# A change to a kernel

A Trainium2 kernel in raw Bass. Each change is traced through the code before it is run; then its result is given, and at the end why.

## The inputs

From the reference program:

~~~python
kernel_name = 'mk_adaln_d1_jaxref_r2_a8e631'
~~~

The reference program's inputs, by name, type and shape:

~~~text
L0_attn_x: float32 [2, 4096, 512]
L0_attn_time_maa_x: float32 [512]
L0_attn_time_maa_wkvrg: float32 [5, 512]
L0_attn_tm_w1: float32 [512, 160]
L0_attn_tm_w2: float32 [5, 32, 512]
L0_attn_time_decay: float32 [512]
L0_attn_td_w1: float32 [512, 64]
L0_attn_td_w2: float32 [64, 512]
L0_attn_time_faaaa: float32 [16, 32]
L0_attn_Wr: float32 [512, 512]
L0_attn_Wk: float32 [512, 512]
L0_attn_Wv: float32 [512, 512]
L0_attn_Wg: float32 [512, 512]
L0_attn_Wo: float32 [512, 512]
L0_attn_ln_w: float32 [512]
L0_attn_ln_b: float32 [512]
L0_ffn_w_gate: float32 [1408, 512]
L0_ffn_w_up: float32 [1408, 512]
L0_ffn_w_down: float32 [512, 1408]
L0_c: float32 [2, 512]
L0_wmod: float32 [512, 3072]
~~~

## The kernel

This version passes the check below. Parts that the changes do not touch are left out, as marked.

~~~python
from contextlib import ExitStack
import math
import concourse.bass as bass
from concourse import mybir
import numpy as np
F32 = mybir.dt.float32
F32R = mybir.dt.float32r
U8 = mybir.dt.uint8
U32 = mybir.dt.uint32
ALU = mybir.AluOpType
ACT = mybir.ActivationFunctionType
AX_X = mybir.AxisListType.X
HEADS = [slice(r, r + 32) for r in range(0, 128, 32)]
E_MAX = 1e30
P = 128
B, T, C = 2, 4096, 512
H, K = 16, 32
G = C // P
HG = P // K
A_RANK, D_RANK = 32, 64
NMIX = 5
TC = 128
# ... lines 23 to 32 left out
I_FF = 1408
NB = 16
# ... lines 35 to 48 left out
    def __init__(self, ctx, nc, name, per, step=1):
        self.sem = ctx.enter_context(nc.semaphore(name))
        self.per, self.step = per, step
    def at(self, chunk, k=None):
        return chunk * (self.per * self.step) + (self.per if k is None else k) * self.step
def after(eng, signal, chunk, k=None):
    value = signal.at(chunk, k)
    if not isinstance(value, int) or value > 0:
        eng.wait_ge(signal.sem, value)
# ... lines 58 to 73 left out
def gate_of(dve, row, psum, above, below, step):
    n = 0
    for b in range(B):
        dve.tensor_scalar(above[:, b * C:(b + 1) * C], psum[b][:], 0.0, None, ALU.is_ge).then_inc(step, 1)
        dve.tensor_scalar(below[:, b * C:(b + 1) * C], psum[b][:], 0.0, None, ALU.is_lt).then_inc(step, 1)
    dve.wait_ge(step, 2 * B)
    for b in range(B):
        a, z = above[:, b * C:(b + 1) * C], below[:, b * C:(b + 1) * C]
        dve.scalar_tensor_tensor(a, psum[b][:], 0.25, a, ALU.max, ALU.mult).then_inc(step, 1)
        dve.scalar_tensor_tensor(z, psum[b][:], -0.25, z, ALU.min, ALU.mult).then_inc(step, 1)
    dve.wait_ge(step, 4 * B)
    dve.tensor_tensor(row[:].rearrange("p b n -> p (b n)"), above, below, ALU.add).then_inc(step, 1)
def attention(nc, x1, x, maa_x, maa, tm_w1, tm_w2, decay, td_w1, td_w2, faaaa, Wr, Wk, Wv, Wg, Wo,
              ln_w, ln_b, c_in, wmod, ident_in, diag_in, pick_in, ni=NI):
    with ExitStack() as ctx:
        ctx.enter_context(nc.allow_non_contiguous_dma(reason="per-channel columns, a few hundred bytes each"))
        def sb(name, shape, dt=F32):
            return ctx.enter_context(nc.sbuf_tensor(name, shape, dt))
        def sig(name, per, step=1):
            return Signal(ctx, nc, name, per, step)
# ... lines 94 to 111 left out
        neg_half = sb("neg_half", [P, B * H])
# ... lines 113 to 117 left out
        sx, xxx = sb("sx", [P, G, B, TC]), sb("xxx", [P, G, B, TC])
# ... lines 119 to 163 left out
        with nc.Block() as blk:
            @blk.sync
            def _(sp):
                def load(dst, src):
                    sp.dma_start(dst, src).then_inc(loaded, 16)
                    n_loads[0] += 1
                sp.dma_start(kvar[:, 0:2].rearrange("p a g b t -> p (a g b t)").rearrange("p (g n) -> p g n", g=G),
                             wmod[:, 0:C].rearrange("(g p) n -> p g n", p=P)).then_inc(mod_loaded, 16)
                sp.dma_start(kvar[:, 2:4].rearrange("p a g b t -> p (a g b t)").rearrange("p (g n) -> p g n", g=G),
                             wmod[:, C:2 * C].rearrange("(g p) n -> p g n", p=P)).then_inc(mod_loaded, 16)
                sp.dma_start(rcol_flat[:, 0:G * C].rearrange("p (g n) -> p g n", g=G),
                             wmod[:, 2 * C:3 * C].rearrange("(g p) n -> p g n", p=P)).then_inc(mod_loaded, 16)
# ... lines 176 to 205 left out
            def _(dve):
# ... lines 207 to 222 left out
                nc.vector.tensor_reduce(wv_mean, wv_heads, AX_X, ALU.add).then_inc(set_step, 1)
# ... lines 224 to 257 left out
        hT_done = sig("hT_done", 2)
# ... lines 259 to 319 left out
        def pe_scores(pe, c, n):
# ... lines 321 to 326 left out
            for g in range(G):
                X = (g * B + b) * Q + q
                for d in HEADS:
                    nc.tensor.matmul(sc[d, g * NS:(g + 1) * NS], kvar[d, 0, g, b, 32 * q:32 * q + 32], rcol[d, X, 0:M1], start=True, stop=True)
            for g in range(G):
                X = (g * B + b) * Q + q
# ... lines 333 to 342 left out
        def pe_y(pe, c, n):
# ... lines 344 to 350 left out
            for g in range(G):
                X = (g * B + b) * Q + q
# ... lines 353 to 439 left out
        def pe_body(pe, i, do_p, do_w, do_f, more, more2):
# ... lines 441 to 466 left out
            if more:
# ... lines 468 to 471 left out
        def act_hT(act, i):
            after(act, xnT_done, i, 1)
            after(act, xf_done_v, i - 1)
            after(act, xf_done_p, i - 1)
            if not isinstance(i, int) or i > 0:
                nc.scalar.activation(hT[:, :, :, 0:1], hT[:, :, :, TC:TC + 1], ACT.Copy).then_inc(hT_shift.sem, 1)
                after(act, hT_shift, i - 1)
            for b in range(B):
                after(act, xnT_done, i, b + 1)
                for g in range(G):
                    last = nc.scalar.activation(hT[:, g, b, 1:], XT[b][:, g * P:(g + 1) * P], ACT.Identity,
                                                bias=col_sa[:, g, b:b + 1], scale=col_ca[:, g, b:b + 1])
                last.then_inc(hT_done.sem, 1)
# ... lines 485 to 490 left out
        def act_stack(act, i):
# ... lines 492 to 494 left out
            for j in range(NMIX):
                f = ORDER[j]
                src = slice(A_RANK * (f % 4), A_RANK * (f % 4 + 1))
                for part in range(4):
                    last = nc.scalar.activation(m_stack[A_RANK * part:A_RANK * (part + 1), j, :], m_part[part % 2][src, f // 4, :], ACT.Copy)
                last.then_inc(m_stacked.sem, 1)
        def act_yT(act, c, b):
            after(act, y_done, c, 4 * b + 4)
            after(act, yS_done, c - 1)
            nc.scalar.activation(yT[:, :, b, :], YB[:].rearrange("p (g t) -> p g t", g=G), ACT.Copy).then_inc(yT_done.sem, 1)
# ... lines 505 to 508 left out
        def act_affine(act, c):
            after(act, yn_done, c)
            for g in range(G):
                last = nc.scalar.activation(yn[:, g], yn[:, g], ACT.Identity, bias=col_lnb[:, g:g + 1], scale=col_lnw[:, g:g + 1])
            last.then_inc(aff_done.sem, 1)
        def act_xn(act, i):
            after(act, nmr_done, i)
            after(act, der, i - 2)
            for b in range(B):
                last = nc.scalar.activation(xn[:, b], x_tok[:, b], ACT.Identity, bias=nmr[:, b:b + 1], scale=rstd[:, b:b + 1])
            last.then_inc(xn_done.sem, 1)
        def act_w(act, i):
# ... lines 521 to 524 left out
            nc.scalar.activation(flat4(wT), flat4(wexp), ACT.Exp, scale=-1.0).then_inc(w_done.sem, 1)
        def act_fg(act, i):
# ... lines 527 to 529 left out
            nc.scalar.activation(F4[:, :, 1:2], w4[:, :, 0:1], ACT.Copy)
            nc.scalar.activation(G4[:, :, 2:3], w4[:, :, 3:4], ACT.Copy).then_inc(fg_done.sem, 1)
        def act_k(act, i, h):
            after(act, proj_done, i, h + 1)
            nc.scalar.activation(kvar[:, 0, 2 * h:2 * h + 2].rearrange("p g b t -> p (g b t)"), PROJ[h][:], ACT.Copy).then_inc(k_done.sem, 1)
        def act_r(act, i, h):
            after(act, proj_done, i, 2 + h + 1)
            nc.scalar.activation(rT[:, 2 * h:2 * h + 2].rearrange("p g b t -> p (g b t)"), PROJ[h][:], ACT.Copy).then_inc(r_done.sem, 1)
            x0 = 2 * h * B * Q
            nc.scalar.activation(rcol[:, x0:x0 + 2 * B * Q, S1:S2].rearrange("p x (j e) -> p x j e", e=3),
                                 PROJ[h][:].rearrange("p (x j e) -> p x j e", j=8, e=4)[:, :, :, 1:4], ACT.Copy)
            for g in (2 * h, 2 * h + 1):
                x0 = g * B * Q
                last = nc.scalar.activation(rcol[:, x0:x0 + B * Q, 0:32], PROJ[h][:, (g % 2) * BT:(g % 2 + 1) * BT].rearrange("p (x t) -> p x t", t=32),
                                            ACT.Copy, scale=col_u[:, g:g + 1])
            last.then_inc(ru_done.sem, 1)
        def act_m1(act, i):
            after(act, der, i, 12)
            nc.scalar.activation(rcol[:, :, M1:M2].rearrange("p x (h t) -> p x h t", h=2), rp.rearrange("p x (h t) -> p x h t", h=2)[:, :, :, 4:16],
                                 ACT.Copy).then_inc(m1_done.sem, 1)
        kx = lambda a: kvar[:, a].rearrange("p g b t -> p (g b t)").rearrange("p (x t) -> p x t", t=32)
        def act_k32(act, i):
            after(act, derk, i, 2)
            after(act, kT_done, i - 1)
            nc.scalar.activation(kx(3)[:, :, 16:32], kx(2)[:, :, 16:32], ACT.Copy).then_inc(k32_done.sem, 1)
        def act_gu(act, i, h):
# ... lines 556 to 558 left out
            nc.scalar.activation(part(gate), SMALL[:], ACT.Tanh, scale=0.5)
            nc.scalar.activation(part(gu), SMALL[:], ACT.Copy).then_inc(gu_done.sem, 1)
        def act_body(act, i, do_p, do_w, do_f, more, more2):
# ... lines 562 to 569 left out
            if more:
# ... lines 571 to 580 left out
            if more:
                act_hT(act, i + 1)
# ... lines 583 to 590 left out
            if more:
                act_m(act, i + 1)
            if more:
# ... lines 594 to 596 left out
        def pool_rstd(pool, i):
            after(pool, mv_done, i)
            nc.gpsimd.tensor_tensor(rstd[:], ve[:], neg_half[:, 0:B], ALU.pow).then_inc(rstd_done.sem, 1)
            after(pool, rstd_done, i)
            nc.gpsimd.tensor_tensor(nmr[:], negmu[:], rstd[:], ALU.mult).then_inc(nmr_done.sem, 1)
        def pool_body(pool, i, do_p, do_w, do_f, more, more2):
            c, f = i - 1, i - 2
            def mixadd(j):
                after(pool, mixed, i, j + 1)
                nc.gpsimd.tensor_tensor(xf[:, j % NXF].rearrange("p g b t -> p (g b) t"), xf[:, j % NXF].rearrange("p g b t -> p (g b) t"),
                                        hT[:, :, :, 1:].rearrange("p g b t -> p (g b) t"), ALU.add).then_inc(xf_done_p.sem, 1)
            if do_p:
                mixadd(1)
                if more:
# ... lines 611 to 614 left out
            if do_w:
                after(pool, var_done, c)
                nc.gpsimd.tensor_tensor(yrs[:], yvar[:], neg_half[:], ALU.pow).then_inc(yrs_done.sem, 1)
        def dve_ln(dve, i):
# ... lines 619 to 628 left out
            nc.vector.tensor_scalar(ve[:], mv[:, :, 1], EPS, None, ALU.add).then_inc(mv_done.sem, 1)
        def dve_sx(dve, i):
            after(dve, hT_done, i)
            h0 = hT[:, :, :, 0:TC].rearrange("p g b t -> p (g b) t")
            h1 = hT[:, :, :, 1:].rearrange("p g b t -> p (g b) t")
            nc.vector.tensor_tensor(sx[:].rearrange("p g b t -> p (g b) t"), h0, h1, ALU.subtract).then_inc(sx_done.sem, 1)
            after(dve, sx_done, i)
            after(dve, w_done, i - 1)
            for g in range(G):
                last = nc.vector.scalar_tensor_tensor(xxx[:, g], sx[:, g], col_maax[:, g:g + 1], hT[:, g, :, 1:], ALU.mult, ALU.add)
            last.then_inc(xxx_done.sem, 1)
        def dve_m(dve, i):
            after(dve, mf_done, i)
            nc.vector.tensor_tensor(m_part[1][:, 0], m_full[:, 0], m_hi[:, 0], ALU.subtract)
            nc.vector.tensor_tensor(m_part[1][0:A_RANK, 1], m_full[0:A_RANK, 1], m_hi[0:A_RANK, 1], ALU.subtract).then_inc(m_done.sem, 1)
        def dve_mix(dve, i, j):
# ... lines 645 to 649 left out
            for g in range(G):
                last = nc.vector.scalar_tensor_tensor(xf[:, j % NXF, g], PROJ[g // 2][:, (g % 2) * BT:(g % 2 + 1) * BT].rearrange("p (b t) -> p b t", b=B),
                                                      col_maa[:, ORDER[j], g:g + 1], sx[:, g], ALU.add, ALU.mult)
            last.then_inc(mixed.sem, 1)
            if j == 0:
                after(dve, mixed, i, 1)
                nc.vector.tensor_tensor(xf[:, 0].rearrange("p g b t -> p (g b) t"), xf[:, 0].rearrange("p g b t -> p (g b) t"),
                                        hT[:, :, :, 1:].rearrange("p g b t -> p (g b) t"), ALU.add).then_inc(xf_done_v.sem, 1)
# ... lines 658 to 661 left out
        def dve_der_w(dve, i):
# ... lines 663 to 672 left out
            tt(T4[:].unsqueeze(2), G4[:, :, 0:1], w4[:, :, 0:1], ALU.mult).then_inc(der.sem, 1)
# ... lines 674 to 683 left out
            tt(T16[:].rearrange("p x e -> p (x e)").unsqueeze(2), ST[:, :, 0:1], t4[:, :, 0:1], ALU.mult).then_inc(der.sem, 1)
            after(dve, der, i, 10)
            tt(T32[:].unsqueeze(2), T16[:, :, 0:1], T16[:, :, 1:2], ALU.mult).then_inc(der.sem, 1)
        def dve_der_k(dve, i):
# ... lines 688 to 693 left out
            tt(kv[:, 2].rearrange("p (x e) -> p x e", e=4), kv[:, 1].rearrange("p (x e) -> p x e", e=4),
               ST[:].rearrange("p x e -> p (x e)").unsqueeze(2).to_broadcast([P, NX * 8, 4]), ALU.mult).then_inc(derk.sem, 1)
            after(dve, derk, i, 2)
            tt(kx(3)[:, :, 0:16], kx(2)[:, :, 0:16], T16[:, :, 1:2].to_broadcast([P, NX, 16]), ALU.mult).then_inc(derk.sem, 1)
        def dve_der_r(dve, i, more):
# ... lines 699 to 703 left out
            if more:
# ... lines 705 to 708 left out
            tt(rcol[:, :, S3:M1].unsqueeze(3), s2[:, :, :, 1:2], w5[:, :, :, 1:2], ALU.mult)
            t8 = T4[:].rearrange("p (x j) -> p x j", j=8)
            for h in range(2):
                last = tt(rcol[:, :, M2 + 8 * h:M2 + 8 * h + 8].rearrange("p x (j e) -> p x j e", e=4),
                          rp[:, :, 16 * h + 8:16 * h + 16].rearrange("p x (j e) -> p x j e", e=4),
                          t8[:, :, 4 * h + 1:4 * h + 3].unsqueeze(3).to_broadcast([P, NX, 2, 4]), ALU.mult)
            pt = PT[:].rearrange("p (x h) j -> p x h j", h=2)
            after(dve, y_done, i - 1)
            tt(r32[:, :, 0:16].rearrange("p x (j e) -> p x j e", e=4), rp[:, :, 0:16].rearrange("p x (j e) -> p x j e", e=4),
               pt[:, :, 0].unsqueeze(3).to_broadcast([P, NX, 4, 4]), ALU.mult)
            tt(rcol[:, :, X0:SEND].rearrange("p x (j e) -> p x j e", e=4), rp[:, :, 16:32].rearrange("p x (j e) -> p x j e", e=4),
               pt[:, :, 1].unsqueeze(3).to_broadcast([P, NX, 4, 4]), ALU.mult).then_inc(der.sem, 1)
            after(dve, der, i, 14)
            tt(rcol[:, :, M3:X0].rearrange("p x (h e) -> p x h e", e=4), rcol[:, :, M2:M3].rearrange("p x (h j e) -> p x h j e", j=2, e=4)[:, :, :, 1],
               T4[:].rearrange("p (x h j) -> p x h j", h=2, j=4)[:, :, :, 1].unsqueeze(3).to_broadcast([P, NX, 2, 4]), ALU.mult).then_inc(der.sem, 1)
            tt(r32[:, :, 16:32], rcol[:, :, X0:SEND], T16[:, :, 0:1].to_broadcast([P, NX, 16]), ALU.mult).then_inc(der.sem, 1)
# ... lines 725 to 731 left out
        def dve_A(dve, c, n):
# ... lines 733 to 741 left out
            nc.vector.tensor_tensor(a, sc[:, :, 0:32], diag[:].unsqueeze(1).to_broadcast([P, G, 32]), ALU.mult).then_inc(A_step.sem, 1)
            xb = (b * Q + q)
            t32 = T32[:].rearrange("p (g x) -> p g x", g=G)[:, :, xb:xb + 1].to_broadcast([P, G, K])
# ... lines 745 to 749 left out
            step = [1]
            def copy(dst, src, mask, done=None):
                settled_then(dve, mod_used, A_step, c, A_STEPS * n + step[0])
                step[0] += 1
                nc.vector.copy_predicated(dst, mask, src).then_inc((done or A_step).sem, 1)
            def level(m, keep, lo, hi, done=None):
                k, w = m - keep, 32 // m
                src = (sc[:, :, lo:hi] if lo < M1 else scm[:, :, lo - M1:hi - M1]).rearrange("p g (r k) -> p g r k", k=k)
                mask = pick[:, lo - S1:hi - S1].rearrange("p (r k) -> p r k", k=k).unsqueeze(1).to_broadcast([P, G, w, k])
                copy(a.rearrange("p g (r m) -> p g r m", m=m)[:, :, :, keep:], src, mask, done)
# ... lines 760 to 765 left out
            nc.vector.tensor_tensor(state[:, b, (q + 1) % Q], s_tmp[:], SC[n % 2][:, G * NS:G * NS + G * K].rearrange("p (g v) -> p g v", g=G), ALU.add).then_inc(state_done.sem, 1)
            level(4, 2, S2, S3)
            level(4, 3, S3, M1, A_done)
            assert step[0] == A_STEPS + 1
# ... lines 770 to 772 left out
        def dve_var(dve, c):
            after(dve, ysq_done, c)
            nc.vector.tensor_reduce(yvar[:], flat4(yn).rearrange("p (x v) -> p x v", v=K), AX_X, ALU.add).then_inc(var_done.sem, 1)
            after(dve, var_done, c, 1)
            nc.vector.tensor_scalar(yvar[:], yvar[:], 1.0 / K, EPS, ALU.mult, ALU.add).then_inc(var_done.sem, 1)
        def dve_yn(dve, c):
            after(dve, yrs_done, c)
            nc.vector.tensor_tensor(yS[:], yS[:], yrs[:].unsqueeze(2).to_broadcast([P, NX, K]), ALU.mult).then_inc(ys_scaled.sem, 1)
# ... lines 781 to 786 left out
        def dve_g(dve, c):
            after(dve, gu_done, c)
            nc.vector.scalar_tensor_tensor(flat4(gate), flat4(gate), 1.0, flat4(gu), ALU.add, ALU.mult).then_inc(g_done.sem, 1)
        def dve_out(dve, f, b):
            after(dve, wo_done, f, b + 1)
            after(dve, xres_loaded, f)
            nc.vector.tensor_tensor(xres[:, b], SMALL[:], xres[:, b], ALU.add).then_inc(x1_done.sem, 1)
        def dve_body(dve, i, do_p, do_w, do_f, more, more2):
            c, f = i - 1, i - 2
            for n in range(8):
# ... lines 797 to 802 left out
                if n == 2 and more:
# ... lines 804 to 816 left out
            if more:
# ... lines 818 to 822 left out
            if do_p:
                dve_der_r(dve, i, more)
            if more:
# ... lines 826 to 832 left out
        def run(eng, body):
# ... lines 834 to 836 left out
            per = math.gcd(ni - 5, 9)
            with eng.Fori(0, (ni - 5) // per) as lap:
                for k in range(per):
                    body(eng, per * lap + (3 + k), True, True, True, True, True)
# ... lines 841 to 844 left out
        with nc.Block() as blk:
# ... lines 846 to 858 left out
            def _(act):
                act_xn(act, 0)
                act_hT(act, 0)
# ... lines 862 to 870 left out
                dve_ln(dve, 0)
                dve_sx(dve, 0)
                dve_m(dve, 0)
                run(dve, dve_body)
W_SLICES = [(0, 480), (480, 944), (944, 1408)]
KF = I_FF // P
# ... lines 877 to 882 stand in the diff
        ctx.enter_context(nc.allow_non_contiguous_dma(reason="per-channel columns, a few hundred bytes each"))
        def sb(name, shape, dt=F32, stack=ctx):
            return stack.enter_context(nc.sbuf_tensor(name, shape, dt))
        def sig(name, per, step=1):
            return Signal(ctx, nc, name, per, step)
        bank = [ctx.enter_context(nc.psum_tensor(f"fbank{i}", [P, 512], F32)) for i in range(8)]
        gT, uT = sb("gT", [P, 2, G, I_FF], F16), sb("uT", [P, 2, G, I_FF], F16)
        dT = sb("dT", [P, 2, KF, C], F16)
# ... lines 891 to 897 stand in the diff
            raw_g, raw_u, raw_d = ts("raw_g", [P, KF, C]), ts("raw_u", [P, KF, C]), ts("raw_d", [P, G, I_FF])
            nbw = KF * NBX
            sc, inv = ts("sc", [P, 3, nbw]), ts("inv", [P, 3, nbw])
            wmax, wall, wpow = ts("wmax", [P, 3]), ts("wall", [P, 3]), ts("wpow", [P, 3])
            qa, qb, qm = ts("qa", [P, 2, I_FF]), ts("qb", [P, 2, I_FF]), ts("qm", [P, 2, I_FF])
            hi, lo = ts("hi", [P, 2, I_FF], F16), ts("lo", [P, 2, I_FF], F16)
# ... lines 904 to 906 left out
            MOD_AT = (KF + 3, KF + 6, KF + 9)
            items = [(0, r) for r in range(KF)] + [(1, r) for r in range(KF)] + [(2, r) for r in range(G)]
# ... lines 909 to 922 left out
            with nc.Block() as blk:
                @blk.sync
                def _(sp):
# ... lines 926 to 931 left out
                    for m in range(3):
                        if m < 2:
                            sp.wait_ge(b_done.sem, KF)
                        else:
                            sp.wait_ge(modf_done.sem, 2)
                        sp.dma_start(mods[m % 2], wmod[:, (3 + m) * C:(4 + m) * C].rearrange("(g p) n -> p g n", p=P)).then_inc(mod_loaded[m].sem, 16)
                @blk.scalar
                def _(act):
# ... lines 940 to 942 left out
                    nc.scalar.activation(ident16[:], ident[:], ACT.Copy).then_inc(c_ready.sem, 1)
                    def high(n):
                        t = items[n][0]
                        w = I_FF if t == 2 else C
# ... lines 947 to 949 left out
                        nc.scalar.activation(hi[:, n % 2, 0:w], qb[:, n % 2, 0:w], ACT.Copy).then_inc(hi_done.sem, 1)
                    high(0)
                    for n, (t, r) in enumerate(items):
# ... lines 953 to 955 left out
                        for part in range(2):
                            ps = bank[4 + 2 * (n % 2) + part]
                            if t < 2:
                                dst = (gT, uT)[t][:, part, :, r * P:(r + 1) * P]
                                last = nc.scalar.activation(dst, ps[:, 0:G * P // 2].bitcast(F16).rearrange("p (g n) -> p g n", g=G), ACT.Copy)
                            else:
                                last = nc.scalar.activation(dT[:, part, 0:8, r * P:(r + 1) * P], ps[:].bitcast(F16).rearrange("p (g n) -> p g n", g=8), ACT.Copy)
                                last = nc.scalar.activation(dT[:, part, 8:KF, r * P:(r + 1) * P],
                                                            bank[part][:, 0:192].bitcast(F16).rearrange("p (g n) -> p g n", g=3), ACT.Copy)
                        last.then_inc(wT_used.sem, 1)
# ... lines 966 to 972 stand in the diff
                    def times_scale(n):
                        t, r = items[n]
                        w = I_FF if t == 2 else C
                        nb = w // NB
                        blocks = lambda ap: ap.rearrange("p (n k) -> p n k", k=NB)
                        pool.wait_ge(q_step.sem, q_step.at(n, 5))
                        if n >= 2:
                            pool.wait_ge(split_done.sem, n - 1)
                        nc.gpsimd.tensor_tensor(blocks(qb[:, n % 2, 0:w]), blocks(qa[:, n % 2, 0:w]),
                                                sc[:, t, r * nb:(r + 1) * nb].unsqueeze(2).to_broadcast([P, nb, NB]), ALU.mult).then_inc(b_done.sem, 1)
                    def split(n):
                        w = I_FF if items[n][0] == 2 else C
# ... lines 985 to 987 left out
                        nc.gpsimd.tensor_tensor(lo[:, n % 2, 0:w], qb[:, n % 2, 0:w], hi[:, n % 2, 0:w], ALU.subtract).then_inc(split_done.sem, 1)
# ... lines 989 to 994 left out
                def _(dve):
                    for t in range(3):
                        dve.wait_ge(raw_loaded[t].sem, 16)
                        flat = raws[t][:].rearrange("p a b -> p (a b)").rearrange("p (n k) -> p n k", k=NB)
                        nc.vector.tensor_reduce(sc[:, t], flat, AX_X, ALU.max, apply_absolute_value=True).then_inc(row_max.sem, 1)
# ... lines 1000 to 1002 left out
                    for t in range(3):
                        nc.vector.tensor_reduce(wmax[:, t:t + 1], sc[:, t], AX_X, ALU.max).then_inc(scaled.sem, 1)
                    nc.vector.reciprocal(inv[:], sc[:]).then_inc(scaled.sem, 1)
                    dve.wait_ge(all_max.sem, 1)
                    nc.vector.tensor_scalar(wpow[:].bitcast(U32), wall[:].bitcast(U32), 0x7F800000, None, ALU.bitwise_and).then_inc(scaled.sem, 1)
                    dve.wait_ge(scaled.sem, 5)
                    nc.vector.tensor_scalar(undo[:], wpow[:], 1.0 / HEAD, None, ALU.mult).then_inc(scaled.sem, 1)
                    dve.wait_ge(scaled.sem, 6)
                    nc.vector.reciprocal(wpow[:], undo[:]).then_inc(scaled.sem, 1)
# ... lines 1012 to 1016 left out
                    for n, (t, r) in enumerate(items):
                        w = I_FF if t == 2 else C
                        nb = w // NB
                        p = n % 2
                        blocks = lambda ap: ap.rearrange("p (n k) -> p n k", k=NB)
                        bc = lambda ap: ap[:, t, r * nb:(r + 1) * nb].unsqueeze(2).to_broadcast([P, nb, NB])
# ... lines 1023 to 1025 left out
                        nc.vector.tensor_tensor(blocks(a), blocks(raws[t][:, r]), bc(inv), ALU.mult).then_inc(q_step.sem, 1)
                        dve.wait_ge(q_step.sem, q_step.at(n, 1))
                        nc.vector.tensor_scalar(m.bitcast(U32), a.bitcast(U32), 0x7F800000, None, ALU.bitwise_and).then_inc(q_step.sem, 1)
                        dve.wait_ge(q_step.sem, q_step.at(n, 2))
                        nc.vector.tensor_scalar(m, m, 1.0, MAGIC, ALU.max, ALU.mult).then_inc(q_step.sem, 1)
                        dve.wait_ge(q_step.sem, q_step.at(n, 3))
                        nc.vector.tensor_tensor(a, a, m, ALU.add).then_inc(q_step.sem, 1)
                        dve.wait_ge(q_step.sem, q_step.at(n, 4))
                        nc.vector.tensor_tensor(a, a, m, ALU.subtract).then_inc(q_step.sem, 1)
                        if n == 1:
                            dve.wait_ge(c_ready.sem, 1)
                            for b in range(B):
                                last = nc.vector.tensor_copy(c_b[:, b], c_s[:, :, b:b + 1].to_broadcast([P, G, P]))
# ... lines 1039 to 1043 left out
                        if n == MOD_AT[1] + 3:
                            dve.wait_ge(modf_done.sem, 4)
                            for b in range(B):
                                nc.vector.tensor_scalar(row_cb[:, b], bank[2 + b][:], 1.0, None, ALU.add).then_inc(row_step.sem, 1)
# ... lines 1048 to 1052 left out
                def _(pe):
# ... lines 1054 to 1063 left out
                    for n, (t, r) in enumerate(items):
# ... lines 1065 to 1068 left out
                        elif n >= 2:
                            pe.wait_ge(wT_used.sem, n - 1)
                        for part, src in enumerate((hi, lo)):
                            for k in range(G if t < 2 else KF):
                                ps = bank[4 + 2 * p + part] if k < 8 else bank[part]
                                o = (k % 8) * P // 2
                                last = nc.tensor.transpose(ps[:, o:o + P // 2].bitcast(F16), src[:, p, k * P:(k + 1) * P], ident16[:])
# ... lines 1076 to 1079 left out
        TR = bank[4:6]
        DN = bank[6:8]
        xl = sb("xl", [P, 2, C])
        stats, mv, ve, rstd = sb("statsf", [P, 2, 6]), sb("mvf", [P, 2, 2]), sb("vef", [P, 2]), sb("rstdf", [P, 2])
        negmu, nmr = sb("negmuf", [P, 2]), sb("nmrf", [P, 2])
        hx, mx = sb("hx", [P, C]), sb("mx", [P, C])
        q16x, q16h = sb("q16x", [P, C], F16), sb("q16h", [P, I_FF], F16)
        sx, ix = sb("sxf", [P, 5, NBX]), sb("ixf", [P, NBX])
        sh, ih = sb("shf", [P, 5, NBH]), sb("ihf", [P, NBH])
        s16x, s16h = sb("s16x", [P, 2, NBX], F16), sb("s16h", [P, 2, NBH], F16)
        xp, hp = sb("xp", [P, 2, 4]), sb("hp", [P, 2, 4])
        xq = sb("xq", [P, 2, C], F16)
        hq = sb("hq", [P, 2, I_FF], F16)
        xqT = sb("xqT", [P, 2, 2, G, P], F16)
        hqT = sb("hqT", [P, 2, KF, P], F16)
        sil = sb("sil", [P, 2, 480])
        h = sb("h", [P, 2, I_FF])
        mh = sb("mh", [P, I_FF])
        xr, tmpo = sb("xr", [P, 2, C]), sb("tmpo", [P, C])
        und = sb("und", [P, 2, 3])
        xl_loaded = [sig(f"xl_loaded{u}", 1, 16) for u in range(2)]
        xr_loaded = [sig(f"xr_loaded{u}", 1, 16) for u in range(2)]
        out_stored = [sig(f"out_stored{u}", 1, 16) for u in range(2)]
        st_done, mv_done, ve_done = sig("st_donef", 1), sig("mv_donef", 1), sig("ve_donef", 1)
        rstd_done, nmr_done = sig("rstd_donef", 1), sig("nmr_donef", 1)
# ... lines 1105 to 1115 stand in the diff
        scaled_out, out_done = sig("scaled_out", 1), sig("out_donef", 1)
        def two_more(n):
# ... lines 1118 to 1155 stand in the diff
            k = [0]
            def link(ins):
                ins.then_inc(step.sem, 1)
                k[0] += 1
                after(dve, step, n, k[0])
            V = nc.vector
            link(V.tensor_reduce(s[:, 0], blocks(src), AX_X, ALU.max, apply_absolute_value=True))
            link(V.tensor_scalar(s[:, 1], s[:, 0], 1.0 / 6.0, 1e-12, ALU.mult, ALU.max))
# ... lines 1164 to 1194 stand in the diff
                b, ts_ = tile_of(j + 1, u)
                sp.dma_start(xl[:, u], x1[b, ts_, :]).then_inc(xl_loaded[u].sem, 16)
            if do_m:
                after(sp, out_stored[u], j - 1)
                b, ts_ = tile_of(j, u)
                sp.dma_start(xr[:, u], x1[b, ts_, :]).then_inc(xr_loaded[u].sem, 16)
            if do_out:
# ... lines 1202 to 1206 left out
            after(dve, xl_loaded[u], j)
            nc.vector.bn_stats(stats[:, u], xl[:, u]).then_inc(st_done.sem, 1)
        def dve_ln2(dve, u, n):
            settled_then(dve, all_max.sem, st_done, n)
            nc.vector.bn_aggr(mv[:, u], stats[:, u]).then_inc(mv_done.sem, 1)
            after(dve, mv_done, n)
            nc.vector.tensor_scalar(negmu[:, u:u + 1], mv[:, u, 0:1], -1.0, None, ALU.mult)
# ... lines 1214 to 1220 stand in the diff
            lo_, hi_ = W_SLICES[s]
            w = hi_ - lo_
            after(dve, sil_done, n, s + 1)
            pair = (3 * u + s) % 2
# ... lines 1225 to 1231 stand in the diff
            after(dve, ustep, n)
            after(dve, out_done, n - 1)
            nc.vector.scalar_tensor_tensor(tmpo[:], DN[u][:], hp[:, u, 3:4], row_gb[:, u], ALU.mult, ALU.mult).then_inc(scaled_out.sem, 1)
        ustep = sig("ustep", 1)
        def dve_body(dve, j, u, n, do_m, do_out, more):
            jn = j if u == 0 else j + 1
            if do_m:
                dve_h(dve, u, n, 0)
            if more:
                dve_xq(dve, jn, 1 - u, n + 1)
            if do_m:
# ... lines 1243 to 1246 left out
            if do_m:
                dve_h(dve, u, n, 2)
                dve_hq(dve, u, n)
            if do_out:
                dve_out(dve, j if u else j - 1, 1 - u, n - 1)
        def pool_x(pool, u, n):
            after(pool, ve_done, n)
            nc.gpsimd.tensor_tensor(rstd[:, u:u + 1], ve[:, u:u + 1], neg_half[:], ALU.pow).then_inc(rstd_done.sem, 1)
# ... lines 1255 to 1257 left out
            nc.gpsimd.tensor_tensor(hx[:], hx[:], row_cb[:, u], ALU.mult).then_inc(mod1.sem, 1)
            after(pool, mod1, n)
            nc.gpsimd.tensor_tensor(hx[:], hx[:], row_sb[:, u], ALU.add).then_inc(mod2.sem, 1)
        def pool_xlow(pool, n):
            low_part(pool, n, C, q16x, s16x, xq_done, xq, xlow_done, lambda: after(pool, xT_done, n - 1))
        def pool_body(pool, j, u, n, do_m, do_out, more):
            if more:
# ... lines 1265 to 1267 left out
            if do_m:
                low_part(pool, n, I_FF, q16h, s16h, hq_done, hq, hlow_done, lambda: after(pool, hT_done, n - 1))
            if do_out:
                v = 1 - u
                after(pool, xr_loaded[v], j if u else j - 1)
                after(pool, scaled_out, n - 1)
                nc.gpsimd.tensor_tensor(xr[:, v], xr[:, v], tmpo[:], ALU.add).then_inc(out_done.sem, 1)
        def act_ln(act, u, n):
# ... lines 1276 to 1299 stand in the diff
                    pair = (3 * u + s) % 2
                    after(act, gu_done, n, s + 1)
                    after(act, h_done, n if s >= 2 else n - 1, s - 1 if s >= 2 else s + 2)
# ... lines 1303 to 1343 stand in the diff
                    pair = (3 * u + s) % 2
                    w = hi_ - lo_
                    if s == 0:
                        after(pe, xT_used, n)
                    after(pe, h_done, n if s >= 2 else n - 1, s - 1 if s >= 2 else s + 2)
                    for t, W in ((0, gT), (1, uT)):
                        k = 0
                        for a, b_ in ((0, 0), (0, 1), (1, 0)):
                            for g in range(G):
                                last = nc.tensor.matmul(GU[2 * pair + t][:, 0:w], xqT[:, u, a, g, :], W[:, b_, g, lo_:hi_],
                                                        start=(k == 0), stop=(k == 3 * G - 1))
                                k += 1
# ... lines 1356 to 1379 stand in the diff
            nj = nt // 2
            if first:
                first(eng)
            body(eng, 0, 0, 0, True, False, True)
            body(eng, 0, 1, 1, True, True, nj > 1)
            if nj > 2:
                per = math.gcd(nj - 2, 5)
                with eng.Fori(0, (nj - 2) // per) as lap:
                    for k in range(per):
                        j = per * lap + (1 + k)
# ... lines 1390 to 1395 left out
        with nc.Block() as blk:
            @blk.sync
            def _(sp):
                for u in range(2):
                    sp.dma_start(xl[:, u], x1[u, 0:P, :]).then_inc(xl_loaded[u].sem, 16)
                def body(sp, j, u, n, do_m, do_out, more):
                    nj = nt // 2
                    last = isinstance(j, int) and j >= nj - 1
                    sp_body(sp, j, u, n, do_m, do_out, do_m and not last)
# ... lines 1405 to 1408 left out
            def _(pool):
                def first(pool):
# ... lines 1411 to 1413 left out
                run(pool, pool_body, first)
            @blk.vector
            def _(dve):
                def first(dve):
                    dve_ln(dve, 0, 0, 0)
                    dve_ln2(dve, 0, 0)
                    dve_xq(dve, 0, 0, 0)
                    dve_ln(dve, 0, 1, 1)
                    dve_ln2(dve, 1, 1)
                run(dve, dve_body, first)
            @blk.scalar
# ... lines 1425 to 1430 stand in the diff
            @blk.tensor
            def _(pe):
                run(pe, pe_body, lambda pe: pe_xT(pe, 0, 0))
def adaln_rwkv6_fp4_ffn(nc, x, maa_x, maa, tm_w1, tm_w2, decay, td_w1, td_w2, faaaa, Wr, Wk, Wv, Wg, Wo, ln_w, ln_b,
                        w_gate, w_up, w_down, c_in, wmod, ident_in, diag_in, pick_in, out):
    x1 = nc.dram_tensor("x_after_attention", [B, T, C], F32).ap()
# ... lines 1437 to 1442 left out
def kernel(**inputs):
# ... lines 1444 to 1452 left out
    args.append(nc.dram_tensor("out", (B, T, C), F32, kind="ExternalOutput").ap())
    adaln_rwkv6_fp4_ffn(nc, *args)
    return _run(nc, [arrays], core_ids=[0]).results[0]["out"]
~~~

## The check

Each version is built for the chip and then run in the instruction-level simulator with its race detector on. The run must end, and the outputs must be finite and agree with the reference within bounds. A version can fail by a data race, a semaphore race, a deadlock, NaN or inf, wrong values, a read of memory that it has not written, or a refusal by the build. The simulator fills memory that was never written with NaN and refuses most reads of bytes that still belong to an earlier tile. The race detector takes semaphore waits and drains, with what follows from them, as order. Queue order serves between TensorE's matmuls and transposes, except in the row-tile case below; on another engine it does not order a compute instruction's write after an earlier compute instruction's read, whatever the distance. It also counts as data races, when nothing orders them, two engines on one PSUM bank and 32-partition quadrant, reads included; two matmuls from different row tiles of one tiling mode into one bank and quadrant; and two Pool instructions in which different Q7 cores both read or both write the same 16 partitions, the cores being counted from each operand's start partition. A wait on an engine's compute instruction covers its earlier compute instructions. Most reads of SBUF or PSUM bytes last written under another tensor's name are refused, padding included.

## Change 1, to the kernel above

~~~diff
--- before.py
+++ after.py
@@ -877,6 +877,8 @@
 NBX, NBH = C // NB, I_FF // NB
 F16 = mybir.dt.float16
 MAGIC = 1.5 * 2.0 ** 22
+GRID_SCALE, GRID_SHIFT = 2.0 ** 22, -4.0
+GRID = 1.5 * GRID_SCALE
 HEAD = 256.0
 def feed_forward(nc, out, x1, w_gate, w_up, w_down, c_in, wmod, ident_in, nt=2 * NI):
     with ExitStack() as ctx:
@@ -891,7 +893,7 @@
         row_cb, row_sb, row_gb = sb("row_cb", [P, B, C]), sb("row_sb", [P, B, C]), sb("row_gb", [P, B, C])
         ident, ident16 = sb("ident_f", [P, P]), sb("ident16", [P, P], F16)
         undo = sb("undo", [P, 3])
-        neg_half, neg_magic = sb("neg_half_f", [P, 1]), sb("neg_magic", [P, 1])
+        neg_half, grid_shift = sb("neg_half_f", [P, 1]), sb("grid_shift", [P, 1])
         with ExitStack() as tmp:
             def ts(name, shape, dt=F32):
                 return sb(name, shape, dt, tmp)
@@ -966,7 +968,7 @@
                 @blk.gpsimd
                 def _(pool):
                     nc.gpsimd.memset(neg_half[:], -0.5)
-                    nc.gpsimd.memset(neg_magic[:], -MAGIC)
+                    nc.gpsimd.memset(grid_shift[:], GRID_SHIFT)
                     pool.wait_ge(scaled.sem, 3)
                     nc.gpsimd.partition_all_reduce(wall[:], wmax[:], P, bass.bass_isa.ReduceOp.max).then_inc(all_max.sem, 1)
                     pool.wait_ge(scaled.sem, 8)
@@ -1105,11 +1107,11 @@
         ln_done, mod1, mod2 = sig("ln_donef", 1), sig("mod1f", 1), sig("mod2f", 1)
         xstep, hstep = sig("xstep", 16), sig("hstep", 16)
         xq_done, hq_done = sig("xq_done", 1), sig("hq_done", 1)
-        H_STEPS = 12
-        relu_done = sig("relu_done", 1)
+        Q_STEPS, Q_SCALED = 12, 4
+        xgrid_done, hgrid_done = sig("xgrid_done", 1), sig("hgrid_done", 1)
         xlow_done, hlow_done = sig("xlow_done", 1), sig("hlow_done", 1)
         xT_done, xT_used = sig("xT_done", 1), sig("xT_used", 1)
-        hT_done, hT_used = sig("hTf_done", 3), sig("hTf_used", 3)
+        hT_done, hT_used = sig("hTf_done", 4), sig("hTf_used", 4)
         gu_done, sil_done, h_done = sig("gu_done", 3), sig("sil_done", 3), sig("h_done", 3)
         und_done = sig("und_done", 1)
         down_done = sig("down_done", 1)
@@ -1118,38 +1120,7 @@
             return not isinstance(n, int) or n + 2 < nt
         def tile_of(j, u):
             return u, bass.ts(j, P)
-        def quantise_h(dve, u, n):
-            src, m, s, pw = h[:, u], mh[:], sh, hp[:, u]
-            blocks = lambda ap: ap.rearrange("p (n k) -> p n k", k=NB)
-            bc = lambda ap: ap.unsqueeze(2).to_broadcast([P, NBH, NB])
-            k = [0]
-            def link(ins):
-                ins.then_inc(hstep.sem, 1)
-                k[0] += 1
-                after(dve, hstep, n, k[0])
-            V = nc.vector
-            link(V.tensor_reduce(s[:, 0], blocks(src), AX_X, ALU.max, apply_absolute_value=True))
-            link(V.tensor_scalar(s[:, 1], s[:, 0], 1.0 / 6.0, 1e-12, ALU.mult, ALU.max))
-            V.tensor_reduce(pw[:, 0:1], s[:, 1], AX_X, ALU.max)
-            link(V.reciprocal(ih[:], s[:, 1]))
-            link(V.tensor_tensor(blocks(src), blocks(src), bc(ih[:]), ALU.mult))
-            V.tensor_scalar(pw[:, 1:2].bitcast(U32), pw[:, 0:1].bitcast(U32), 0x7F800000, None, ALU.bitwise_and)
-            link(V.tensor_scalar(m.bitcast(U32), src.bitcast(U32), 0x7F800000, None, ALU.bitwise_and))
-            link(V.tensor_scalar(pw[:, 2:3], pw[:, 1:2], 1.0 / HEAD, None, ALU.mult))
-            link(V.reciprocal(pw[:, 3:4], pw[:, 2:3]))
-            link(V.tensor_scalar(s[:, 2], s[:, 1], pw[:, 3:4], -1.0, ALU.mult, ALU.mult))
-            link(V.scalar_tensor_tensor(s[:, 3], s[:, 2], 32769.0, s[:, 2], ALU.mult, ALU.subtract))
-            link(V.scalar_tensor_tensor(s[:, 4], s[:, 2], 32769.0, s[:, 3], ALU.mult, ALU.subtract))
-            after(dve, hlow_done, n - 1)
-            V.tensor_copy(s16h[:, 0], s[:, 4])
-            V.tensor_tensor(s16h[:, 1], s[:, 2], s[:, 4], ALU.subtract)
-            after(dve, relu_done, n)
-            link(V.scalar_tensor_tensor(src, m, MAGIC, src, ALU.add, ALU.add))
-            link(V.scalar_tensor_tensor(q16h[:], m, MAGIC, src, ALU.add, ALU.subtract))
-            after(dve, hT_done, n - 1)
-            V.tensor_tensor(blocks(hq[:, 0]), blocks(q16h[:]), bc(s16h[:, 0]), ALU.mult).then_inc(hq_done.sem, 1)
-            assert k[0] == H_STEPS
-        def quantise(dve, n, w, src, m, q, s, inv, s16, pw, step, dst, done, freed, q_free, scales=None):
+        def quantise(dve, n, w, src, m, q, s, inv, s16, pw, step, grid_done, dst, done, freed, q_free, scales=None):
             nb = w // NB
             blocks = lambda ap: ap.rearrange("p (n k) -> p n k", k=NB)
             bc = lambda ap: ap.unsqueeze(2).to_broadcast([P, nb, NB])
@@ -1164,31 +1135,30 @@
             V.tensor_reduce(pw[:, 0:1], s[:, 1], AX_X, ALU.max)
             link(V.reciprocal(inv[:], s[:, 1]))
             link(V.tensor_tensor(blocks(src), blocks(src), bc(inv[:]), ALU.mult))
-            V.tensor_scalar(pw[:, 1:2].bitcast(U32), pw[:, 0:1].bitcast(U32), 0x7F800000, None, ALU.bitwise_and)
-            link(V.tensor_scalar(m.bitcast(U32), src.bitcast(U32), 0x7F800000, None, ALU.bitwise_and))
-            V.tensor_scalar(pw[:, 2:3], pw[:, 1:2], 1.0 / HEAD, None, ALU.mult)
-            link(V.tensor_scalar(m, m, 1.0, MAGIC, ALU.max, ALU.mult))
-            V.reciprocal(pw[:, 3:4], pw[:, 2:3])
-            link(V.tensor_tensor(src, src, m, ALU.add))
-            V.tensor_scalar(s[:, 2], s[:, 1], pw[:, 3:4], None, ALU.mult)
+            link(V.tensor_scalar(pw[:, 1:2].bitcast(U32), pw[:, 0:1].bitcast(U32), 0x7F800000, None, ALU.bitwise_and))
+            link(V.tensor_scalar(pw[:, 2:3], pw[:, 1:2], 1.0 / HEAD, None, ALU.mult))
+            link(V.reciprocal(pw[:, 3:4], pw[:, 2:3]))
             if scales:
                 scales()
-            q_free()
-            link(V.tensor_tensor(q[:], src, m, ALU.subtract))
+            link(V.tensor_scalar(s[:, 2], s[:, 1], pw[:, 3:4], -1.0, ALU.mult, ALU.mult))
             link(V.scalar_tensor_tensor(s[:, 3], s[:, 2], 32769.0, s[:, 2], ALU.mult, ALU.subtract))
             link(V.scalar_tensor_tensor(s[:, 4], s[:, 2], 32769.0, s[:, 3], ALU.mult, ALU.subtract))
+            q_free()
             V.tensor_copy(s16[:, 0], s[:, 4])
-            link(V.tensor_tensor(s16[:, 1], s[:, 2], s[:, 4], ALU.subtract))
+            V.tensor_tensor(s16[:, 1], s[:, 2], s[:, 4], ALU.subtract)
+            after(dve, grid_done, n)
+            link(V.scalar_tensor_tensor(src, m, GRID, src, ALU.max, ALU.add))
+            link(V.scalar_tensor_tensor(q[:], m, GRID, src, ALU.max, ALU.subtract))
             freed()
             V.tensor_tensor(blocks(dst[:, 0]), blocks(q[:]), bc(s16[:, 0]), ALU.mult).then_inc(done.sem, 1)
-            assert k[0] == 11
+            assert k[0] == Q_STEPS
         def low_part(pool, n, w, q, s16, high, dst, done, freed):
             nb = w // NB
             blocks = lambda ap: ap.rearrange("p (n k) -> p n k", k=NB)
             freed()
             after(pool, high, n)
             nc.gpsimd.tensor_tensor(blocks(dst[:, 1]), blocks(q[:]), s16[:, 1].unsqueeze(2).to_broadcast([P, nb, NB]), ALU.mult).then_inc(done.sem, 1)
-        xstep.per, hstep.per = 11, H_STEPS
+        xstep.per, hstep.per = Q_STEPS, Q_STEPS
         def sp_body(sp, j, u, n, do_m, do_out, more):
             if more:
                 after(sp, ln_done, n)
@@ -1214,7 +1184,7 @@
             nc.vector.tensor_scalar(ve[:, u:u + 1], mv[:, u, 1:2], EPS, None, ALU.add).then_inc(ve_done.sem, 1)
         def dve_xq(dve, j, u, n):
             after(dve, mod2, n)
-            quantise(dve, n, C, hx[:], mx[:], q16x, sx, ix, s16x, xp[:, u], xstep, xq, xq_done, lambda: after(dve, xT_done, n - 1),
+            quantise(dve, n, C, hx[:], mx[:], q16x, sx, ix, s16x, xp[:, u], xstep, xgrid_done, xq, xq_done, lambda: after(dve, xT_done, n - 1),
                      lambda: after(dve, xlow_done, n - 1),
                      lambda: nc.vector.tensor_scalar(und[:, u, 0:2], undo[:, 0:2], xp[:, u, 2:3], None, ALU.mult).then_inc(und_done.sem, 1))
         def dve_h(dve, u, n, s):
@@ -1225,7 +1195,8 @@
             nc.vector.scalar_tensor_tensor(h[:, u, lo_:hi_], GU[2 * pair + 1][:, 0:w], und[:, u, 1:2], sil[:, pair, 0:w], ALU.mult, ALU.mult).then_inc(h_done.sem, 1)
         def dve_hq(dve, u, n):
             after(dve, h_done, n)
-            quantise_h(dve, u, n)
+            quantise(dve, n, I_FF, h[:, u], mh[:], q16h, sh, ih, s16h, hp[:, u], hstep, hgrid_done, hq, hq_done, lambda: after(dve, hT_done, n - 1),
+                     lambda: after(dve, hlow_done, n - 1))
         def dve_out(dve, j, u, n):
             after(dve, down_done, n)
             nc.vector.tensor_scalar(hp[:, u, 3:4], hp[:, u, 2:3], undo[:, 2:3], None, ALU.mult).then_inc(ustep.sem, 1)
@@ -1276,24 +1247,24 @@
             after(act, nmr_done, n)
             after(act, xstep, n - 1)
             nc.scalar.activation(hx[:], xl[:, u], ACT.Identity, bias=nmr[:, u:u + 1], scale=rstd[:, u:u + 1]).then_inc(ln_done.sem, 1)
-        def act_relu(act, n):
-            after(act, hstep, n, 5)
-            nc.scalar.activation(mh[:], mh[:], ACT.Relu, bias=neg_magic[:], scale=MAGIC).then_inc(relu_done.sem, 1)
+        def act_grid(act, n, step, src, m, done):
+            after(act, step, n, Q_SCALED)
+            nc.scalar.activation(m, src, ACT.Abs, bias=grid_shift[:], scale=GRID_SCALE).then_inc(done.sem, 1)
         def act_xT(act, u, n):
             after(act, xT_done, n)
             after(act, gu_done, n - 2)
             nc.scalar.activation(xqT[:, u].rearrange("p a g t -> p (a g t)"), TR[0][:].bitcast(F16), ACT.Copy).then_inc(xT_used.sem, 1)
-        def act_hT(act, m, half):
-            for t in ((0, 1), (2,))[half]:
-                after(act, hT_done, m, t + 1)
-                if t == 0:
-                    after(act, down_done, m - 1)
-                ps = TR[(1, 0, 1)[t]]
-                if t < 2:
-                    last = nc.scalar.activation(hqT[:, t, 0:8].rearrange("p k t -> p (k t)"), ps[:].bitcast(F16), ACT.Copy)
-                else:
-                    last = nc.scalar.activation(hqT[:, :, 8:KF], ps[:, 0:384].bitcast(F16).rearrange("p (a k t) -> p a k t", a=2, k=3), ACT.Copy)
-                last.then_inc(hT_used.sem, 1)
+        def act_hT(act, m, t, v=0):
+            after(act, hT_done, m, t + 1)
+            if t == 0:
+                after(act, down_done, m - 1)
+            if t < 2:
+                dst, src = hqT[:, 0, 4 * t:4 * t + 4], (TR[1], DN[v])[t][:, 0:256].bitcast(F16).rearrange("p (k t) -> p k t", k=4)
+            elif t == 2:
+                dst, src = hqT[:, 1, 0:8], TR[1][:].bitcast(F16).rearrange("p (k t) -> p k t", k=8)
+            else:
+                dst, src = hqT[:, :, 8:KF], TR[0][:, 0:384].bitcast(F16).rearrange("p (a k t) -> p a k t", a=2, k=3)
+            nc.scalar.activation(dst, src, ACT.Copy).then_inc(hT_used.sem, 1)
         def act_body(act, j, u, n, do_m, do_out, more):
             if do_m:
                 for s, (lo_, hi_) in enumerate(W_SLICES):
@@ -1303,41 +1274,47 @@
                     if s == 0:
                         after(act, und_done, n)
                     nc.scalar.activation(sil[:, pair, 0:hi_ - lo_], GU[2 * pair][:, 0:hi_ - lo_], ACT.Silu, scale=und[:, u, 0:1]).then_inc(sil_done.sem, 1)
+                    if s == 0 and more:
+                        act_grid(act, n + 1, xstep, hx[:], mx[:], xgrid_done)
             if do_out:
                 act_hT(act, n - 1, 0)
+                act_hT(act, n - 1, 1, u)
+            if more:
+                act_xT(act, 1 - u, n + 1)
+            if do_out:
+                act_hT(act, n - 1, 2)
             if two_more(n):
                 act_ln(act, u, n + 2)
             if do_out:
-                act_hT(act, n - 1, 1)
+                act_hT(act, n - 1, 3)
             if do_m:
-                act_relu(act, n)
-            if more:
-                act_xT(act, 1 - u, n + 1)
+                act_grid(act, n, hstep, h[:, u], mh[:], hgrid_done)
         def pe_xT(pe, u, n):
             after(pe, xq_done, n)
             after(pe, xlow_done, n)
-            after(pe, hT_used, n - 2, 2)
+            after(pe, hT_used, n - 2)
             for part in range(2):
                 for g in range(G):
                     o = (part * G + g) * P // 2
                     last = nc.tensor.transpose(TR[0][:, o:o + P // 2].bitcast(F16), xq[:, part, g * P:(g + 1) * P], ident16[:])
             last.then_inc(xT_done.sem, 1)
-        def pe_hT(pe, m, half, xT_before):
-            if half == 0:
+        def pe_hT(pe, m, t, xT_before, v=0):
+            if t == 0:
                 after(pe, hq_done, m)
+                after(pe, hT_used, m - 1, 3)
+            elif t == 1:
+                after(pe, scaled_out, m - 1)
+            elif t == 2:
                 after(pe, hlow_done, m)
-            for t in ((0, 1), (2,))[half]:
-                if t == 0:
-                    after(pe, hT_used, m - 1)
-                elif t == 1:
-                    after(pe, xT_used, xT_before)
-                else:
-                    after(pe, hT_used, m, 1)
-                ps = TR[(1, 0, 1)[t]]
-                todo = [(t, k) for k in range(8)] if t < 2 else [(a, k) for a in range(2) for k in range(8, KF)]
-                for x_, (a, k) in enumerate(todo):
-                    last = nc.tensor.transpose(ps[:, x_ * P // 2:(x_ + 1) * P // 2].bitcast(F16), hq[:, a, k * P:(k + 1) * P], ident16[:])
-                last.then_inc(hT_done.sem, 1)
+                after(pe, hT_used, m, 1)
+            elif t == 3:
+                after(pe, xT_used, xT_before)
+            todo = ([(0, k) for k in range(4)], [(0, k) for k in range(4, 8)], [(1, k) for k in range(8)],
+                    [(a, k) for a in range(2) for k in range(8, KF)])[t]
+            ps = (TR[1], DN[v], TR[1], TR[0])[t]
+            for x_, (a, k) in enumerate(todo):
+                last = nc.tensor.transpose(ps[:, x_ * P // 2:(x_ + 1) * P // 2].bitcast(F16), hq[:, a, k * P:(k + 1) * P], ident16[:])
+            last.then_inc(hT_done.sem, 1)
         def pe_body(pe, j, u, n, do_m, do_out, more):
             if do_m:
                 for s, (lo_, hi_) in enumerate(W_SLICES):
@@ -1356,24 +1333,27 @@
                     last.then_inc(gu_done.sem, 1)
             if do_out:
                 m = n - 1
-                pe_hT(pe, m, 0, n if do_m else m)
-                after(pe, scaled_out, m - 2)
-                k = 0
-                for kks in (range(8), range(8, KF)):
-                    if k:
-                        if more:
-                            pe_xT(pe, 1 - u, n + 1)
-                        after(pe, hT_used, m)
-                    for a, b_ in ((0, 0), (0, 1), (1, 0)):
-                        if k == 0:
-                            after(pe, hT_used, m, 1)
-                        elif k == 16:
-                            pe_hT(pe, m, 1, m)
-                            after(pe, hT_used, m, 2)
-                        for kk in kks:
-                            last = nc.tensor.matmul(DN[1 - u][:], hqT[:, a, kk, :], dT[:, b_, kk, :], start=(k == 0), stop=(k == 3 * KF - 1))
-                            k += 1
-                last.then_inc(down_done.sem, 1)
+                pe_hT(pe, m, 0, None)
+                pe_hT(pe, m, 1, None, u)
+                if more:
+                    pe_xT(pe, 1 - u, n + 1)
+                def down(ks, a, b_, first=False, end=False):
+                    for kk in ks:
+                        last = nc.tensor.matmul(DN[1 - u][:], hqT[:, a, kk, :], dT[:, b_, kk, :], start=(first and kk == 0), stop=(end and kk == KF - 1))
+                    return last
+                after(pe, hT_used, m, 1)
+                down(range(4), 0, 0, first=True)
+                after(pe, hT_used, m, 2)
+                down(range(4, 8), 0, 0)
+                pe_hT(pe, m, 2, None)
+                down(range(8), 0, 1)
+                pe_hT(pe, m, 3, n + 1 if more else (n if do_m else m))
+                after(pe, hT_used, m, 3)
+                down(range(8), 1, 0)
+                after(pe, hT_used, m)
+                down(range(8, KF), 0, 0)
+                down(range(8, KF), 0, 1)
+                down(range(8, KF), 1, 0, end=True).then_inc(down_done.sem, 1)
             elif more:
                 pe_xT(pe, 1 - u, n + 1)
         def run(eng, body, first=None):
@@ -1425,6 +1405,7 @@
             def _(act):
                 def first(act):
                     act_ln(act, 0, 0)
+                    act_grid(act, 0, xstep, hx[:], mx[:], xgrid_done)
                     act_xT(act, 0, 0)
                     act_ln(act, 1, 1)
                 run(act, act_body, first)
~~~

### Trace

1. Hunks in order.
   - Constants: GRID_SCALE, GRID_SHIFT and GRID are added; MAGIC stays.
   - `neg_magic` becomes `grid_shift`, [P,1], filled with -4.0 by the Pool memset.
   - Signals: `relu_done` goes, `xgrid_done` and `hgrid_done` come. `hT_done`/`hT_used` go from 3 to 4 per chunk.
   - `quantise_h` is removed; one `quantise` serves both paths with 12 links. It touches hx/mx/q16x/s16x and h/mh/q16h/s16h.
   - `act_relu` becomes `act_grid` (Abs), reading hx or h[:,u] and writing mx or mh.
   - `act_hT` takes t=0..3 over TR[1], DN[v], TR[1], TR[0].
   - `act_body` is reordered: grid for n+1 after the first Silu, then hT 0, hT 1, xT, hT 2, ln, hT 3, grid for h.
   - `pe_xT` waits on the whole of `hT_used` for chunk n-2, no longer on its count 2.
   - `pe_hT` has four parts, and `pe_body` spells out the down matmuls.
   - The ACT `first` gains `act_grid(0)`.

2. Arithmetic of `act_grid`. It gives m = |2^22·a - 4|, then `max` with 1.5·2^22.
   - Below |a| = 1.5, m is GRID and the spacing is 0.5.
   - At a = 2, m = 2^23 - 4 and the sum 2^23 - 2 keeps spacing 0.5.
   - At a = 3 the spacing is 1; at a = 5 it is 2. These are the FP4 steps.
   - Does a negative a near -2 go wrong? There m is about 2^23 + 4 and the sum about 2^23 + 2, spacing 1, and -2 is the nearest value either way.
   - Ties at 0.25, 1.75, 2.5 and 5 meet an even m.
   - The sign: q = m - (m + a) = -round(a), and s[:,2] carries -1.0, so the product keeps its sign. The values hold.

3. Link count in `quantise`: reduce 1, scale 2, reciprocal 3, src·inv 4, pw1 5, pw2 6, pw3 7, s2 8, s3 9, s4 10, src 11, q 12. `Q_STEPS` is 12 and `Q_SCALED` is 4, the link that writes src. The assert holds, and ACT reads a finished src.

4. Buffer reuse around `quantise`.
   - Can ACT write mx for n while DVE still reads it for n-1? `after(act, step, n, Q_SCALED)` needs 12n+4, which covers link 12 of n-1.
   - Can the s16 writes overtake the last DVE read of n-1? `q_free()` waits `xlow_done` or `hlow_done` of n-1, and `low_part` waits `high` of n-1, so that read has completed. It also covers the q overwrite.
   - hq and xq half 0 are overwritten after `freed()`, which waits for all transposes of n-1.
   - hx is overwritten by `act_ln` after `xstep` of n-1 is full. ACT's own earlier Abs read is covered too, since DVE waited `grid_done` before link 11.
   - `grid_shift` is written by the Pool memset in the earlier block, under its own name. Abs takes a [P,1] SBUF bias, which ScalarE allows.

5. Start-up order. ACT: ln 0, grid 0 at `xstep` ≥ 4, xT 0, ln 1 at `xstep` ≥ 12. DVE: xq 0 reaches link 10, then waits `xgrid_done` ≥ 1, which ACT provides. PE: `pe_xT(0,0)` has chunk -2, a non-positive value, so no hT wait. Nothing blocks.

6. Body n=0, u=0, do_out False. ACT does Silu 0, then grid for chunk 1 after `xstep` ≥ 16. DVE does h slice 0, then xq 1, which reaches link 4 and later waits the grid. PE takes the `elif more` arm: `pe_xT(1, 1)` waits `hT_used` at chunk -1, which is -4+4 = 0, skipped. This trip completes its xT.

7. Body n=1, u=1, do_m, do_out, more True (nj > 1). On PE, m = 0:
   - `pe_hT(0, 0)` waits `hq_done` ≥ 1; `hT_used` at (-1, 3) is -1, skipped. It writes TR[1] and raises `hT_done` to 1.
   - `pe_hT(0, 1, v=1)`: `scaled_out` at -1 is 0, skipped. It writes DN[1] and raises `hT_done` to 2.
   - `pe_xT(pe, 0, 2)`: `after(pe, hT_used, n - 2)` with n = 2 is chunk 0 with k None, so at(0) = 4. PE waits `hT_used` ≥ 4.

8. Who brings `hT_used` to 4? Each `act_hT` raises it by one.
   - ACT in body 1: `act_hT(0,0)` needs `hT_done` ≥ 1 and gives 1. `act_hT(0,1)` needs ≥ 2 and gives 2.
   - Next is `act_xT(act, 0, 2)`, whose `after(act, xT_done, 2)` needs 3. `xT_done` stands at 2, after chunks 0 and 1, and the third increment is the last transpose of the blocked `pe_xT`.
   - Could ACT reach parts 2 and 3 another way? No: `act_hT(0,2)` waits `hT_done` ≥ 3 and `act_hT(0,3)` waits ≥ 4. Those come from `pe_hT(0,2)` and `pe_hT(0,3)`, which `pe_body` places after `pe_xT`.
   - So PE waits on `hT_used` = 4 while it stands at 2, and its own later instructions are needed to raise it. Even without the ACT block at `act_xT`, PE alone closes the cycle.

9. Is the wait perhaps on an older chunk? The call passes n+1, and n+1-2 = n-1 = m, the chunk in progress. The removed line asked for count 2 of that chunk, which the old first half supplied. The new line asks for all four parts, and only two have been issued. A middle trip n = 5, m = 4: the wait is 4·4+4 = 20, available 18. With more False at the end there is no `pe_xT`, but that trip is never reached.

10. Other places, briefly.
   - Down matmuls: start only at kk = 0 of the first call, stop at the last; 4+4+8+8+3+3+3 = 33 = 3·KF.
   - DN[v] with v = u for the transposes and DN[1-u] for the sums are different banks. DN[u]'s earlier reader is covered by `scaled_out` at m-1.
   - TR[1] between parts 0 and 2 is guarded by `hT_used` (m,1), and across chunks by (m-1,3).
   - TR[0] in part 3 waits `xT_used` of n+1.
   - The 3-D PSUM reads with 4·128 fp16 per partition fit 256 fp32 columns.
   - SBUF growth is nil.

11. Weighing. The arithmetic, link counts and buffer guards hold, and no race turned up on the paths before body 1. The PE wait of step 7 fails on every schedule, at the second body, before any down projection. The forecast is a deadlock.

Verdict before the run: it deadlocks (chance of passing: 2 in 100).

### Result

The version deadlocked.

~~~text
DeadlockException: Deadlock detected!
simulate(): machine quiescent with 41 timeline(s) still parked — deadlock:
  core 0 I-23946: parked on SemWait { wait: SyncWait { sync_type: semaphore, id: 220, ant_name: Some("out_donef"), wait_mode: sem_ge_imm, wait_value: Some(1), wait_reg: None }, receive_overhead_ns: 0 }
  core 0 I-24199: parked on SemWait { wait: SyncWait { sync_type: semaphore, id: 199, ant_name: Some("ln_donef"), wait_mode: sem_ge_imm, wait_value: Some(4), wait_reg: None }, receive_overhead_ns: 35 }
  core 0 I-24734: parked on SemWait { wait: SyncWait { sync_type: semaphore, id: 207, ant_name: Some("hgrid_done"), wait_mode: sem_ge_imm, wait_value: Some(2), wait_reg: None }, receive_overhead_ns: 7 }
  core 0 I-26364: parked on SemWait { wait: SyncWait { sync_type: semaphore, id: 210, ant_name: Some("xT_done"), wait_mode: sem_ge_imm, wait_value: Some(3), wait_reg: None }, receive_overhead_ns: 4 }
  core 0 I-27274: parked on SemWait { wait: SyncWait { sync_type: semaphore, id: 213, ant_name: Some("hTf_used"), wait_mode: sem_ge_imm, wait_value: Some(4), wait_reg: None }, receive_overhead_ns: 29 }
[cut]
~~~

## Trying a fix

Steps 7 to 9 found this. The parked `hTf_used` wait at 4 is `pe_xT(pe, 0, 2)`; the `xT_done` wait at 3 is `act_xT`, which keeps ACT from parts 2 and 3. A repair can wait for the last read of `TR[0]` already issued: part 3 of chunk n-3, not n-2.

~~~diff
--- before.py
+++ after.py
@@ -1293,5 +1293,5 @@
             after(pe, xq_done, n)
             after(pe, xlow_done, n)
-            after(pe, hT_used, n - 2)
+            after(pe, hT_used, n - 3)
             for part in range(2):
                 for g in range(G):
~~~

In body 1 the value becomes 4·(-1)+4 = 0, so the wait is skipped; later bodies ask only for a chunk whose four parts the previous body issued. Part 3 of that chunk is the last transpose group in `TR[0]`, and the earlier xT read is covered by `xT_used`. The reordered ACT and PE sequences then run for the first time past body 1, so a race or value fault there is the remaining risk. Passing is likely. Chance of passing: 85 in 100.

The patched version passed the check.

The pass confirms that the deadlock is gone and shows no second fault; the patched version was not run on a chip. The patch cures the fault and gives up no part of the change and no overlap that the buffers allow. The new wait adds no order on PE: the previous body's `after(pe, hT_used, m)` already took all four counts of chunk n - 3. So the order on `TR[0]` that the try asks for already stood, and leaving out the wait on `hT_used` in `pe_xT` would serve as well (not run).

## Why change 1 failed

The rule that decides the case is that a wait must not need an increment which depends on later instructions of its own stream. It follows from the code. The passing kernel kept it with `after(pe, hT_used, n - 2, 2)`: two of three parts, both already issued on PE. The Trainium skill's "Debugging Trainium Hangs" names unsatisfiable semaphore waits as a cause of hangs, so a chip would hang too (not run).

The trace in hindsight. The forecast of a deadlock was right, by the real cause; steps 7 and 8 decided it. The middle trip of step 9 also recounts: 4·4 + 4 = 20 wanted, 4·4 + 2 = 18 available.

To carry over. When a change splits a transfer into more parts or moves another user of the same bank between them, recompute the chunk and count of each bank-free wait, and check that no increment it needs depends on an instruction after the wait in the waiting engine's own stream.
